# A change to a kernel

A Trainium2 kernel in raw Bass. Each change is traced through the code before it is run; then its result is given, and at the end why.

## The inputs

From the reference program:

~~~python
kernel_name = 'mk_early_fusion_d1_tok_img1024_r4_7d7561'
~~~

The reference program's inputs, by name, type and shape:

~~~text
x: float32 [32, 3, 224, 224]
txt: float32 [32, 128, 256]
L0_tok_W_embed: float32 [768, 256]
L0_tok_b_embed: float32 [256]
L0_tok_pos_embed: float32 [1, 196, 256]
L0_attn_Wq: float32 [8, 32, 32]
L0_attn_Wk: float32 [8, 32, 32]
L0_attn_Wv: float32 [8, 32, 32]
L0_attn_W1: float32 [256, 256]
L0_attn_W2: float32 [256, 256]
L0_attn_gn_w: float32 [256]
L0_attn_gn_b: float32 [256]
L0_ffn_gate_w: float32 [8, 256]
L0_ffn_w1: float32 [8, 256, 1024]
L0_ffn_w2: float32 [8, 1024, 256]
~~~

## The kernel

This version passes the check below. Parts that the changes do not touch are left out, as marked.

~~~python
from contextlib import ExitStack
import concourse.bass as bass
from concourse import mybir
F32 = mybir.dt.float32
F16 = mybir.dt.float16
U32 = mybir.dt.uint32
I32 = mybir.dt.int32
ALU = mybir.AluOpType
ACT = mybir.ActivationFunctionType
AX = mybir.AxisListType
RADD_MAX = bass.bass_isa.ReduceOp.max
P = 128
B = 32
SIDE, PATCH = 14, 16
CIN = 3
WPIX = SIDE * PATCH
NPATCH = SIDE * SIDE
NTXT = 128
S = NPATCH + NTXT
D = 256
DH = D // P
HEADS, HD = 8, 32
HPH = P // HD
HP = NPATCH // 2
CH = ((0, HP), (HP, HP), (NPATCH, NTXT))
NE, FF = 8, 1024
FO = FF // P
CAP = 2 * S // NE
PAD = CAP + 1
SIZES = (3, 4, 4, 4, 4, 4, 4, 3, 2)
NG = len(SIZES)
G = max(SIZES)
FIRST = tuple(sum(SIZES[:g]) for g in range(NG + 1))
GROUP = tuple((g, s) for g in range(NG) for s in range(SIZES[g]))
NX = NG * NE
SL = G * CAP
NC = -(-SL // P)
ROWS = NE * G
ROUNDS = (CAP + 7) // 8
NSENT = ROUNDS * 8 - CAP
RW = S + NSENT
EPS = 1e-5
GUESS = float(0x5F3759DF - 0x00400000 - 0x40000000)
JH = PATCH // 2
CI = CIN * PATCH
ES = CIN * PATCH * PATCH // P
EX = 2 * CI
LEFT = ES
XS = 2048.0
WH = DH * FF
WP = 2 * WH
NA = 3
AQ, AW = 0, 1
RQ, RV, RK, RG = 0, 1, 2, 3
NR = 5
PASSES = ((0, 0), (1, 0), (0, 1))
NH = 3
C_DQ = 0
C_MASK = C_DQ + DH * S
C_KD = C_MASK + HEADS * P
C_FULL = C_KD + HEADS
C_BD = C_FULL + DH
C_ID = C_BD + P
C_ROW = C_ID + P
ROW_SIZES = tuple(sorted(set(SIZES)))
C_ALL = C_ROW + len(ROW_SIZES)
NSMALL = DH * NE + 2 * DH
C_IDX = 3 * P
GAP = {1: 1, 2: 5, 3: 3, 4: 4, 5: 3, 6: 5, 7: 4, 8: 3, 9: 5, 10: 3, 11: 1, 12: 2}
WARM = {1: 3, 2: 10, 3: 4, 4: 7, 6: 7, 7: 5, 8: 3, 10: 9, 12: 3}
GAP_ROUTE = 6
GAP_ROUND = 4
GAP_REST = 8
MIX = ((0, 2, 0, 0, D + NE), (1, 2, D + NE, 0, P), (1, 3, D + NE, P, D + NE), (2, 3, 0, 0, D + NE))
COST = {"gather": 0.648, "mm1": 6 * 0.324, "mm2": 12 * 0.324, "back": 1.3}
def chunks(g):
    n = SIZES[g] * CAP
    return tuple((k0, min(P, n - k0)) for k0 in range(0, n, P))
def group_of(e):
    return e // NE
def on_vector(e):
    return (1, 3) if group_of(e) >= NG - 2 else (3,)
def vector_pairs(e):
    return sum(len(on_vector(k)) for k in range(e))
def fetched(e):
    return 16 * sum(SIZES[group_of(k)] for k in range(e % 2, e + 1, 2))
def pieces(e):
    return sum(len(chunks(group_of(k))) for k in range(e))
def images_before(n, half):
    return (n - half + 1) // 2
QUICK = {"mask": 3, 8: 1, 10: 2, 2: 1, "post": 1, "norm2": 1, 4: ROUNDS}
CALM = ({"mask": 3, 8: 1, 1: 1, 2: 1, "post": 1, 4: 1}, {"mask": ROUNDS})
def calm(g):
    return 0 < g and g + 1 < NG
def rounds_behind(i, where, left):
    if i < FIRST[1]:
        return None, 0
    g, s = GROUP[i][0] - 1, GROUP[i][1]
    if calm(g):
        n = CALM[s].get(where, 0) if s < 2 else 0
    else:
        n = QUICK.get(where, 0) if s == 0 else 0
    return g, min(n, left.get(g, ROUNDS))
def attention_steps():
    left, front = {}, []
    def put(gap, step, i=None, where=None):
        front.append((gap, step))
        if where is not None:
            choose(i, where)
    def choose(i, where):
        g, n = rounds_behind(i, where, left)
        for _ in range(n):
            left[g] = left.get(g, ROUNDS) - 1
            front.append((0, ("choose", g, ROUNDS - 1 - left[g])))
            if not left[g]:
                front.append((0, ("topk", g)))
    put(0, ("attn", 0, 0))
    put(0, ("norm1", 0))
    for p in (1, 2, 3, 4):
        put(GAP[p], ("attn", 0, p))
    for i in range(B):
        g, s = GROUP[i]
        more = i + 1 < B
        for p in (5, 6, 7):
            put(GAP[p], ("attn", i, p))
        if g and s == 0:
            put(0, ("turnp", g - 1))
            put(0, ("choose", g - 1, -1))
        choose(i, "mask")
        put(GAP[8], ("attn", i, 8), i, 8)
        if more:
            put(0, ("attn", i + 1, 0))
        if s == 1 and calm(g - 1):
            put(0, ("index", g - 1))
        put(GAP[9], ("attn", i, 9))
        if more:
            put(0, ("norm1", i + 1))
        put(GAP[10], ("attn", i, 10), i, 10)
        if more:
            put(GAP[1], ("attn", i + 1, 1), i, 1)
            put(GAP[2], ("attn", i + 1, 2), i, 2)
        put(0, ("post", i), i, "post")
        if more:
            put(GAP[3], ("attn", i + 1, 3))
        put(0, ("norm2", i), i, "norm2")
        if more:
            put(GAP[4], ("attn", i + 1, 4), i, 4)
        elif g:
            choose(i, 4)
        put(GAP[11], ("attn", i, 11))
        if g and s == 0 and not calm(g - 1):
            put(0, ("index", g - 1))
        put(GAP[12], ("attn", i, 12))
        if i + 1 == FIRST[g + 1]:
            put(GAP_ROUTE if g + 1 == NG else 0, ("soft", g))
    g = NG - 1
    put(GAP_ROUTE, ("turnp", g))
    put(0, ("choose", g, -1))
    for r in range(ROUNDS):
        put(GAP_ROUND, ("choose", g, r))
    put(0, ("topk", g))
    put(0, ("index", g))
    put(GAP_REST, ("rest",))
    return front
def expert_steps():
    def begin(e):
        return [("mm1", e, 0), ("mm1", e, 1)] + ([("gather", e + 1, hf) for hf in range(DH)] if (e + 1) % NE else [])
    parts, steps = [], [("gather", 0, hf) for hf in range(DH)] + begin(0)
    for e in range(NX):
        steps += [("mm1", e, 2), ("mm1", e, 3)] + ([("back", e - 1)] if e else [])
        steps += [("mm1", e, f) for f in range(4, FO)]
        halves = [[("mm2", e, dh, half) for dh in range(DH)] for half in range(2)]
        if (e + 1) % NE:
            steps += begin(e + 1) + halves[0] + halves[1]
        elif e + 1 < NX:
            parts.append(steps)
            steps = [("gather", e + 1, hf) for hf in range(DH)] + halves[0] + begin(e + 1) + halves[1]
        else:
            steps += halves[0] + halves[1] + [("back", e)]
    return parts + [steps]
def prepare_steps():
    at = {}
    def put(key, kind, n, k=None, *parts):
        for a in parts or (None,):
            at.setdefault(key, []).append((kind, n) if k is None else (kind, n, k, a))
    put(("attn", 0, 6), "reduce", 0, 0, 0, 1)
    put(("attn", 0, 6), "reduce", 0, 1, 0, 1)
    put(("attn", 0, 9), "scales", 0)
    put(("norm1", 1), "reduce", 1, 0, 0, 1)
    put(("attn", 1, 4), "hi", 0, 0, 0, 1)
    put(("attn", 1, 5), "hi", 0, 1, 0, 1)
    put(("attn", 1, 6), "lo", 0, 0, 0, 1)
    put(("attn", 1, 6), "reduce", 1, 1, 0, 1)
    put(("norm1", 2), "scales", 1)
    put(("norm1", 2), "lo", 0, 1, 0, 1)
    put(("attn", 2, 4), "hi", 1, 0, 0, 1)
    put(("attn", 2, 5), "hi", 1, 1, 0, 1)
    put(("attn", 2, 6), "lo", 1, 0, 0, 1)
    put(("norm1", 3), "lo", 1, 1, 0, 1)
    put(("attn", 3, 6), "reduce", 2, 0, 0, 1)
    put(("attn", 3, 6), "reduce", 2, 1, 0, 1)
    for n in range(2, NE):
        e = n - 1
        if n > 2:
            put(("mm2", e - 2, 1, 0), "reduce", n, 0, 0)
            put(("mm2", e - 2, 1, 1), "reduce", n, 0, 1)
            put(("mm1", e - 1, 4), "reduce", n, 1, 0)
            put(("mm1", e - 1, 6), "reduce", n, 1, 1)
        put(("mm1", e, 1), "scales", n)
        put(("mm2", e - 1, 0, 0), "hi", n, 0, 0)
        put(("mm2", e - 1, 0, 1), "hi", n, 0, 1)
        put(("mm1", e, 2), "lo", n, 0, 0)
        put(("mm1", e, 2), "hi", n, 1, 0)
        put(("mm1", e, 3), "lo", n, 0, 1)
        put(("mm1", e, 4), "hi", n, 1, 1)
        put(("mm1", e, 5), "lo", n, 1, 0)
        put(("mm1", e, 7), "lo", n, 1, 1)
    return at
def opens(step):
    if step[0] != "attn" or GROUP[step[1]][0] == 0 or GROUP[step[1]][1] != 1:
        return step[0] == "rest"
    return step[2] == (12 if calm(GROUP[step[1]][0] - 1) else 7)
def with_exponentials(steps):
    merged, owed, ready = [], None, False
    for step in steps:
        if owed is not None and step == ("turnp", owed):
            merged += ([("prob", owed)] if ready else [("exp", owed), ("prob", owed)])
            owed, ready = None, False
        merged.append(step)
        if step[0] == "soft" and 2 <= step[1]:
            owed, ready = step[1], False
        elif step[0] == "soft":
            merged += [("exp", step[1]), ("prob", step[1])]
        elif owed is not None and not ready and step[0] == "mm1" and step[2] == (3 if owed == NG - 2 else 1):
            merged.append(("exp", owed))
            ready = True
        elif owed is not None and ready and step[0] == "attn":
            merged.append(("prob", owed))
            owed, ready = None, False
    return merged
def plan():
    front, parts, at = attention_steps(), expert_steps(), prepare_steps()
    steps, back, share, done, spent = [], [], 0.0, 0.0, 0.0
    def put(step):
        steps.append(step)
        steps.extend(at.get(step, []))
    for k, (gap, step) in enumerate(front):
        done += gap
        while back and spent + COST[back[0][0]] / 2 <= share * done:
            spent += COST[back[0][0]]
            put(back.pop(0))
        put(step)
        if opens(step):
            for left in back:
                put(left)
            back, ahead = parts.pop(0), front[k + 1:]
            stop = next((n + 1 for n, (_, later) in enumerate(ahead) if opens(later)), len(ahead))
            done, spent = 0.0, 0.0
            share = sum(COST[b[0]] for b in back) / max(1.0, sum(gap for gap, _ in ahead[:stop]))
    for left in back:
        put(left)
    return with_exponentials(steps)
def build(nc, x, txt, We, be, pos, Wq, Wk, Wv, W1, W2, gnw, gnb, gate, w1, w2, const, out):
    ctx = ExitStack()
    with ctx:
        def sb(name, shape, dt=F32):
            return ctx.enter_context(nc.sbuf_tensor(name, shape, dt))
        sems = []
        def sem(name):
            h = ctx.enter_context(nc.semaphore(name))
            sems.append(h)
            return h
        wscr = nc.dram_tensor("w_split", (NE, 2, P, WP), F16, kind="Internal").ap()
        scr_x = [nc.dram_tensor(f"x_split{k}", (G * S, 2 * D), F16, kind="Internal").ap() for k in range(3)]
        scr_slot = nc.dram_tensor("choice_slot", (ROWS * CAP, 2), F32, kind="Internal").ap()
        out_rows = out.rearrange("b s d -> (b s) d")
        cst = sb("cst", [P, C_ALL])
        dq = cst[:, C_DQ:C_MASK].rearrange("p (h s) -> p h s", h=DH)
        mask = cst[:, C_MASK:C_KD].rearrange("p (h n) -> p h n", h=HEADS)
        kd = cst[:, C_KD:C_FULL]
        full = cst[:, C_FULL:C_BD]
        bd = cst[:, C_BD:C_ID]
        ident = cst[:, C_ID:C_ROW]
        ident16 = sb("ident16", [P, P], F16)
        we = sb("we", [P, ES, D])
        posb = sb("posb", [P, 2, D])
        aw = sb("aw", [P, 2, NA, DH, P], F16)
        vsum = sb("vsum", [P, DH])
        wv = sb("wv", [P, DH, P])
        w2g = sb("w2g", [P, DH, D + NE])
        undo = sb("undo", [P, 4])
        gn = sb("gn", [P, 2, DH])
        gateT = sb("gateT", [P, DH, NE])
# ... lines 294 to 341 left out
        val = sb("val", [ROWS, 2, RW])
        top = sb("top", [ROWS, ROUNDS * 8])
        topi = sb("topi", [ROWS, ROUNDS * 8], U32)
        pack = sb("pack", [ROWS, CAP, 2])
        xhl = sb("xhl", [P, 2, 3, 2, D], F16)
# ... lines 347 to 358 left out
        def half_of(n, k):
            return raw[(2 * n + k) % 4]
        def hidden(e):
            n = SIZES[group_of(e)] * CAP
            return h1[:, e % 2, :, :, :].rearrange("p k f n -> p (k f n)")[:, 0:2 * FO * n]\
                .rearrange("p (k f n) -> p k f n", k=2, f=FO)
        def split_half(n, k, part):
            return wr[:, n % 2, k, part, :].rearrange("p (a b) -> p a b", a=2)
# ... lines 367 to 377 left out
        pa = ctx.enter_context(nc.psum_tensor("pa", [P, 4, 512], F32))
        pf = ctx.enter_context(nc.psum_tensor("pf", [P, 4, 512], F32))
        turned = pf[:, 0:2, 0:G * PAD].bitcast(F16).rearrange("p b (k s n) -> p b k s n", k=2, s=G)
        def taken(e, hf):
            n = SIZES[group_of(e)]
            return xin[:, e % 2, hf, :, 0:n * CAP].rearrange("p k (s n) -> p k s n", s=n)
# ... lines 384 to 397 left out
        mm = [sem("mm_" + n) for n in names]
        (M_EMB, M_XT, M_Q, M_G, M_ST, M_SA, M_SB, M_RET, M_ROW, M_RT, M_W2, M_NEAR) = mm
        m_wT, c_wT, m_fold = sem("mm_wT"), sem("c_wT"), sem("mm_fold")
        c_gate, m_w2T, c_w2T, m_w2G, c_w2G = (sem(n) for n in ("c_gate", "mm_w2T", "c_w2T", "mm_w2gate", "c_w2gate"))
        c_h, c_st, c_mv, c_rs, c_xh = (sem("c_" + n) for n in ("h", "st", "mv", "rs", "xh"))
        c_xThi, c_xT, c_q, c_k, c_rT, c_kt, c_th, c_s2, c_s2b, c_state = (
            sem("c_" + n) for n in ("xT_hi", "xT", "q", "k", "rT", "kt", "th", "s2", "s2b", "state"))
        c_scA, c_scB, c_sq, c_ss, c_rg, c_rn, c_oT, c_h2 = (
            sem("c_" + n) for n in ("scA", "scB", "sq", "ss", "rg", "rn", "oT", "h2"))
        c_st2, c_mv2, c_rs2, c_nb2, c_xs, c_hi, c_lo, c_std, c_near, c_far, c_lg = (
            sem("c_" + n) for n in ("st2", "mv2", "rs2", "nb2", "xs", "hi", "lo", "std", "near", "far", "lg"))
        c_soft, c_exp, c_prob, m_pT, c_val, c_top, c_pick, m_iT, c_idx = (
            sem("c_" + n) for n in ("soft", "exp", "prob", "pT", "val", "top", "pick", "iT", "idx"))
        m_g, c_g, c_slout, c_gs = sem("mm_gather"), sem("c_gather"), sem("c_slout"), sem("c_gs")
# ... lines 412 to 417 left out
        def patches(t, j, c):
            rows = SIDE // 2
            return t[:, rows * c:rows * (c + 1), :].rearrange("p a (b j) -> p a b j", j=PATCH)[:, :, :, j]
        n_x = 16 * 2 * (CIN + 2)
        def gains(e):
            return e + 1 if e < NE else NE + group_of(e)
        steps = plan()
        with nc.Block(no_gpsimd_drain=True) as block:
            @block.sync
            def _(sp):
                def load_image(i):
                    def rows(c, shift):
                        return x[i, c].rearrange("(a i) w -> i a w", i=PATCH)[:, :, shift:WPIX]
                    for half in range(2):
                        for c in range(CIN):
                            q = CI * half + PATCH * c
                            sp.dma_start(xt[q:q + PATCH, :, 0:WPIX - JH * half], rows(c, JH * half)).then_inc(d_x, 16)
                        q = EX + PATCH * half
                        sp.dma_start(xt[q:q + PATCH, :, :], rows(half, 0)).then_inc(d_x, 16)
                        sp.dma_start(xe[q:q + PATCH, :, 0:WPIX - JH * half], rows(2, JH * half)).then_inc(d_x, 16)
                def load_text(i):
                    sp.dma_start(h[:, i % 2, 2, :], txt[i]).then_inc(d_h[i % 2], 16)
                def load_raw(n, k):
                    dst = half_of(n, k)
                    for a in range(2):
                        if k == 0:
                            sp.dma_start(dst[:, a, :], w1[n, P * a:P * (a + 1), :]).then_inc(d_raw[(2 * n + k) % 4], 16)
                        else:
                            sp.dma_start(dst[:, a, :].rearrange("p (o d) -> p o d", d=D),
                                         w2[n, FF // 2 * a:FF // 2 * (a + 1), :].rearrange("(o p) d -> p o d", p=P))\
                                .then_inc(d_raw[(2 * n + k) % 4], 16)
# ... lines 449 to 472 left out
                for step in steps:
# ... lines 474 to 483 left out
                    elif step[0] == "attn" and step[2] == 11:
                        i = step[1]
                        g, s = GROUP[i]
                        sp.wait_ge(c_hi, i + 1)
                        sp.wait_ge(c_lo, i + 1)
# ... lines 489 to 495 left out
                        sp.dma_start(rows[NPATCH:S],
                                     xhl[:, i % 2, 2, :, :].rearrange("p k d -> p (k d)")).then_inc(d_xh[i % 2], 16)
                    elif step[0] == "post":
                        i = step[1]
                        sp.wait_ge(c_h2, i + 1)
# ... lines 501 to 521 left out
            def _(pe):
                def embed(i):
                    if i == 0:
                        pe.wait_ge(d_we, 16 * 6)
                    pe.wait_ge(d_x, n_x * (i + 1))
                    pe.wait_ge(c_xe, i + 1)
                    for c in range(2):
                        for j in range(ES):
                            last = pe.matmul(pa[0:HP, 0, D * c:D * (c + 1)], patches(xt, j, c), we[:, j, :],
                                             start=j == 0, stop=j == ES - 1)
                    last.then_inc(M_EMB, 1)
                def turn(src, dst, bank):
                    for hf in range(DH):
                        for c, (t0, n) in enumerate(CH):
                            last = pe.transpose(dst[:, bank + hf, t0:t0 + n], src[0:n, c, P * hf:P * (hf + 1)],
                                                ident[0:n, 0:n])
                    return last
# ... lines 539 to 554 left out
                def turn_output_weights():
                    pe.wait_ge(s_v, 4)
                    for hf in range(DH):
                        for dh in range(DH):
                            o = P * (DH * hf + dh)
                            last = pe.transpose(pf[:, 0, o:o + P], w2g[:, hf, P * dh:P * (dh + 1)], ident)
                    last.then_inc(m_w2T, 1)
                def fold_gate():
                    pe.wait_ge(c_w2T, 1)
                    for hf in range(DH):
                        for dh in range(DH):
                            last = pe.matmul(pf[:, 0, NE * hf:NE * (hf + 1)], w2T[:, DH * hf + dh, :], gateT[:, dh, :],
                                             start=dh == 0, stop=dh == DH - 1)
                    last.then_inc(m_w2G, 1)
                def project_q(i):
                    pe.wait_ge(c_k, i + 1)
                    if i == 0:
                        pe.wait_ge(c_ready, 1)
                    for n, (wp, xp) in enumerate(PASSES):
                        if xp:
                            pe.wait_ge(c_xT, i + 1)
                        for hf in range(DH):
                            last = pe.matmul(pa[:, hf, 0:S], aw[:, wp, AQ, hf, :], xT[:, xp, hf, :],
                                             start=n == 0, stop=n == 2, skip_group_check=True)
                    last.then_inc(M_Q, 1)
                def gated(i):
                    pe.wait_ge(c_q, i + 1)
                    for m in range(2):
                        for hf in range(DH):
                            for k, (wp, xp) in enumerate(PASSES):
                                last = pe.matmul(pa[:, m, 0:S], aw[:, wp, AW + m, hf, :], xT[:, xp, hf, :],
                                                 start=hf == 0 and k == 0, stop=hf == DH - 1 and k == 2)
                    last.then_inc(M_G, 1)
                def state(i):
                    pe.wait_ge(c_kt, i + 1)
                    pe.wait_ge(c_s2, i + 1)
                    for hf in range(DH):
                        for c in range(2):
                            o = P * (2 * hf + c)
                            last = pe.matmul(pa[:, 0, o:o + P], kt[0:HP, c, P * hf:P * (hf + 1)],
                                             xh[0:HP, c, P * hf:P * (hf + 1)], start=True, stop=True)
                    last.then_inc(M_ST, 1)
                def scores(c, place):
                    t0, n = CH[c]
                    for head in range(HEADS):
                        hf, r = head // HPH, head % HPH
                        a = slice(HD * r, HD * (r + 1))
                        o = 256 * place + P * hf
                        last = pe.matmul(pa[0:n, r, o:o + n], kT[a, hf, t0:t0 + n], qT[a, hf, t0:t0 + n],
                                         start=True, stop=True)
                    return last
# ... lines 606 to 612 left out
                                      start=c == 1, stop=False, skip_group_check=True)
                    for c, (t0, n) in enumerate(CH):
                        for head in range(HEADS):
                            hf, r = head // HPH, head % HPH
                            last = pe.matmul(pa[HD * r:HD * (r + 1), hf, t0:t0 + n],
                                             xh[0:n, c, HD * head:HD * (head + 1)], sc[0:n, c, head, 0:n],
                                             start=False, stop=True, skip_group_check=True)
                    last.then_inc(M_RET, 1)
                def rows(i):
                    g, s = GROUP[i]
                    pe.wait_ge(c_rT, i + 1)
                    if g and s == 0:
                        pe.wait_ge(c_val, g)
                    for c, (t0, n) in enumerate(CH):
                        bank, o = (2, D * c) if c < 2 else (3, 0)
                        for hf in range(DH):
                            last = pe.matmul(pa[0:n, bank, o + P * hf:o + P * (hf + 1)], rT[:, hf, t0:t0 + n],
                                             wv[:, hf, :], start=True, stop=True)
                        if c:
                            last.then_inc(M_ROW, 1)
                def mix(i):
                    pe.wait_ge(c_oT, i + 1)
                    if i == 0:
                        pe.wait_ge(c_w2G, 1)
                    for c, bank, o, d0, d1 in MIX:
                        t0 = CH[c][0]
                        for hf in range(DH):
                            last = pe.matmul(pa[:, bank, o:o + d1 - d0], oT[:, hf, t0:t0 + P], w2g[:, hf, d0:d1],
                                             start=hf == 0, stop=hf == DH - 1)
                    last.then_inc(M_W2, 1)
                def route_near(i):
                    pe.wait_ge(c_xT, i + 1)
                    if i == 0:
                        pe.wait_ge(c_gate, 4)
                    else:
                        pe.wait_ge(c_far, i)
                    for c, (t0, _) in enumerate(CH):
                        o = 2 * NE * c
                        for k, (xp, m) in enumerate(((0, 2 * NE), (1, NE))):
                            for hf in range(DH):
                                last = pe.matmul(pa[:, 3, o:o + m], xT[:, xp, hf, t0:t0 + P],
                                                 gate16[:, hf, :, :].rearrange("p k e -> p (k e)")[:, 0:m],
                                                 start=k == 0 and hf == 0, stop=k == 1 and hf == DH - 1,
                                                 skip_group_check=True)
                    last.then_inc(M_NEAR, 1)
                def keep_clock(n):
                    for _ in range(n):
                        pe.matmul(pf[:, 3, 0:4 * P], ident16[:, :], ident16[:, :].unsqueeze(1).broadcast_to([P, 4, P]),
                                  start=True, stop=True)
                def attention(i, p):
                    if p == 0:
                        if i == 0:
                            fold_weights()
                        embed(i)
                    elif p == 1:
                        pe.wait_ge(c_xh, i + 1)
                        turn(xh, pa, 0).then_inc(M_XT, 1)
                        if i == 0:
                            turn_output_weights()
                    elif p == 2:
                        project_q(i)
                    elif p == 3:
                        gated(i)
                        route_near(i)
                        if i == 0:
                            fold_gate()
                    elif p == 4:
                        state(i)
                    elif p == 5:
                        pe.wait_ge(c_state, 2 * i + 1)
                        pe.wait_ge(c_near, i + 1)
                        g, s = GROUP[i]
                        if g and s == 1 and not calm(g - 1):
                            pe.wait_ge(c_idx, g)
                        scores(0, 0)
                        scores(1, 1).then_inc(M_SA, 1)
                    elif p == 6:
                        pe.wait_ge(c_scA, i + 1)
                        scores(2, 0).then_inc(M_SB, 1)
                    elif p == 7:
                        retain(i)
                    elif p == 8:
                        rows(i)
                    elif p == 9:
                        pe.wait_ge(c_rn, 2 * i + 2)
                        turn(rn, pa, 2).then_inc(M_RT, 1)
                    elif p == 10:
                        mix(i)
                def turn_choice(g):
                    pe.wait_ge(c_prob, g + 1)
                    for c, (t0, n) in enumerate(CH):
                        last = pe.transpose(pa[0:NE * SIZES[g], 3, t0:t0 + n], prob[0:n, c, 0:NE * SIZES[g]],
                                            ident[0:n, 0:n])
                    last.then_inc(m_pT, 1)
                def turn_index(g):
                    pe.wait_ge(c_pick, g + 1)
                    if calm(g):
                        pe.wait_ge(c_rn, 2 * FIRST[g + 1] + 4)
                    elif g + 1 < NG:
                        pe.wait_ge(c_near, FIRST[g + 1] + 2)
                    else:
                        pe.wait_ge(c_far, B)
                    n = NE * SIZES[g]
                    pe.transpose(pa[0:CAP, 3, C_IDX:C_IDX + n], pack[0:n, :, 0], ident[0:n, 0:n]).then_inc(m_iT, 1)
                def gather(e, hf):
                    g = group_of(e)
                    if hf == 0:
                        pe.wait_ge(d_gath[e % 2], fetched(e))
                    if e % NE:
                        pe.wait_ge(c_gelu, FO * (e - 1) + hf + 1)
                    elif e:
                        pe.wait_ge(c_gelu, FO * e - 1 + hf)
                    for part in range(2):
                        for s in range(SIZES[g]):
                            o = D * part + P * hf
                            last = pe.transpose(turned[:, hf, part, s, 0:CAP], xg[0:CAP, e % 2, s, o:o + P],
                                                ident16[0:CAP, 0:CAP])
                    last.then_inc(m_g, 1)
                def first(e, f):
                    m, n = FO * e + f, SIZES[group_of(e)] * CAP
                    if f == 0:
                        pe.wait_ge(c_g, DH * (e + 1))
                        if e < NE:
                            pe.wait_ge(p_lo, 4 * e + 2)
                        else:
                            pe.wait_ge(d_w[0][e % 2], 16 * ((e - NE) // 2 + 1))
                    if f in (2, 3) and (e + 1) % NE:
                        pe.wait_ge(c_g, DH * (e + 1) + f - 1)
                    if m >= 2:
                        pe.wait_ge(c_gelu, m - 1)
                    k = 0
                    for hf in range(DH):
                        for wp, xp in ((0, 0), (1, 0), (0, 1)):
                            o = FF * hf + P * f
                            last = pe.matmul(pf[:, m % 2, 0:n], wr[:, e % 2, 0, wp, o:o + P], xin[:, e % 2, hf, xp, 0:n],
                                             start=k == 0, stop=k == 5)
                            k += 1
                    last.then_inc(m_1, 1)
                def second(e, dh, half):
                    n = SIZES[group_of(e)] * CAP
                    if dh == 0 and half == 0:
                        if e < NE:
                            pe.wait_ge(p_lo, 4 * e + 4)
                        else:
                            pe.wait_ge(d_w[1][e % 2], 16 * ((e - NE) // 2 + 1))
                        if e:
                            pe.wait_ge(c_y, pieces(e))
                        pe.wait_ge(c_hl, 4 * e + 2)
                    if dh == 0 and half == 1:
                        pe.wait_ge(c_hl, 4 * e + 4)
                    k = 3 * FO // 2 * half
                    for f in range(FO // 2 * half, FO // 2 * (half + 1)):
                        for wp, hp in PASSES:
                            o = D * f + P * dh
                            last = pe.matmul(pf[:, 2 + dh, 0:n], wr[:, e % 2, 1, wp, o:o + P],
                                             hidden(e)[:, hp, f, :], start=k == 0, stop=k == 3 * FO - 1)
                            k += 1
                    if half:
                        last.then_inc(m_2, 1)
                def turn_back(e):
                    pe.wait_ge(c_yT, e + 1)
                    for c, (k0, n) in enumerate(chunks(group_of(e))):
                        bank, o = (2, D * c) if c < 2 else (3, 0)
                        for dh in range(DH):
                            last = pe.transpose(pf[0:n, bank, o + P * dh:o + P * (dh + 1)], yT[:, dh, k0:k0 + n],
                                                ident)
                    last.then_inc(m_b, 1)
                first_window = next(k for k, step in enumerate(steps) if opens(step))
                for k, step in enumerate(steps):
                    if step[0] == "attn":
                        if k <= first_window:
                            keep_clock(WARM.get(step[2], 0))
                        attention(*step[1:])
                    elif step[0] == "turnp":
                        turn_choice(step[1])
                    elif step[0] == "index":
                        turn_index(step[1])
                    elif step[0] == "gather":
# ... lines 791 to 798 left out
            def _(act):
                def load_weights(e, k):
                    if e < NE or e >= NX:
                        return
                    if e < NE + 2:
                        act.wait_ge(p_out[e % 2], 32 * (NE // 2))
                    act.dma_start(wr[:, e % 2, k, :, :].rearrange("p a b -> p (a b)"), wscr[e % NE, k])\
                        .then_inc(d_w[k][e % 2], 16)
# ... lines 807 to 830 left out
                def take_left(i):
                    def col(t, j):
                        return t[EX:P, :, :].rearrange("p a (b j) -> p a b j", j=PATCH)[:, :, :, j:j + 2]
                    act.wait_ge(d_x, n_x * (i + 1))
                    act.copy(col(xt, 0), col(xt, LEFT))
                    act.copy(col(xt, 2), col(xt, JH + LEFT))
                    act.copy(col(xt, 4), col(xe, LEFT)).then_inc(c_xe, 1)
# ... lines 838 to 864 left out
                def leading_rows(i):
                    act.wait_ge(c_nb2, i + 1)
                    if i:
                        act.wait_ge(c_lo, i)
                    for c in range(3):
                        last = act.activation(xs[:, c, :], h2[:, i % 2, c, :], ACT.Identity, bias=nb2[:, c:c + 1],
                                              scale=rs2[:, c:c + 1])
                    last.then_inc(c_xs, 1)
                    act.wait_ge(c_xs, i + 1)
                    if i >= 2:
                        act.wait_ge(d_xh[i % 2], 32 * (i // 2))
                    act.copy(xhl[:, i % 2, :, 0, :], xs[:, :, :]).then_inc(c_hi, 1)
                def first(e, f):
# ... lines 878 to 883 left out
                    if f == FO - 1:
                        load_weights(e + 2, 0)
                    if f % 2 and f // 2 not in on_vector(e):
                        act.wait_ge(c_gelu, m + 1)
                        if f == 1 and e >= 2:
# ... lines 889 to 891 left out
                def second(e):
                    n = SIZES[group_of(e)] * CAP
                    if e:
                        act.wait_ge(m_b, e)
                    for dh in range(DH):
                        act.wait_ge(m_2, DH * e + dh + 1)
                        last = act.copy(yT[:, dh, 0:n], pf[:, 2 + dh, 0:n])
                    last.then_inc(c_yT, 1)
                    load_weights(e + 2, 1)
                def weigh(e):
                    act.wait_ge(m_b, e + 1)
                    act.wait_ge(c_gs, gains(e))
                    if e >= 2:
                        act.wait_ge(d_scat, 16 * pieces(e - 1))
                    for c, (k0, n) in enumerate(chunks(group_of(e))):
                        bank, o = (2, D * c) if c < 2 else (3, 0)
                        act.activation(y[0:n, e % 2, c, :], pf[0:n, bank, o:o + D], ACT.Copy,
                                       scale=gs[0:n, group_of(e) % 2, e % NE, c:c + 1]).then_inc(c_y, 1)
# ... lines 910 to 912 left out
                for k, step in enumerate(steps):
                    if late is not None and (k <= first_window or step[0] in ("mm2", "norm2", "rest")
                                             or step[0] == "soft" and not calm(step[1])):
                        leading_rows(late)
                        late = None
# ... lines 918 to 942 left out
            def _(dve):
                def measure(src, stats, means, n, c_stats, c_means):
                    for c in range(3):
                        last = dve.bn_stats(stats[:, c, :], src[:, c, :])
                    last.then_inc(c_stats, 1)
                    dve.wait_ge(c_stats, n)
                    for c in range(3):
                        last = dve.bn_aggr(means[:, c, :], stats[:, c, :])
                    last.then_inc(c_means, 1)
# ... lines 952 to 970 left out
                def normalise(src, means, scale, out_, done):
                    for c in range(3):
                        last = dve.tensor_scalar(out_[:, c, :], src[:, c, :], means[:, c, 0:1], scale[:, c:c + 1],
                                                 ALU.subtract, ALU.mult)
                    last.then_inc(done, 1)
# ... lines 976 to 1035 left out
                def score_mask(c, place):
                    n = CH[c][1]
                    src = pa[0:n, :, 256 * place:256 * (place + 1)].rearrange("p r (h n) -> p r h n", h=2)[:, :, :, 0:n]
                    dst = sc[0:n, c, :, 0:n].rearrange("p (h r) n -> p r h n", h=2)
                    m = mask[0:n, :, 0:n].rearrange("p (h r) n -> p r h n", h=2)
                    return dve.tensor_tensor(dst, src, m, ALU.mult)
                def attention(i, p):
# ... lines 1043 to 1090 left out
                    elif p == 8:
# ... lines 1092 to 1098 left out
                        for k, (c0, c1, n) in enumerate(((0, 2, HP), (2, 3, NTXT))):
                            dve.tensor_tensor(
                                rn[0:n, c0:c1, :].rearrange("p c (h e) -> p c h e", h=HEADS),
                                pa[0:n, 2 + k, 0:D * (c1 - c0)].rearrange("p (c h e) -> p c h e", h=HEADS, e=HD),
                                rg[0:n, HEADS * c0:HEADS * c1].rearrange("p (c h) -> p c h", h=HEADS)
                                .unsqueeze(3).broadcast_to([n, c1 - c0, HEADS, HD]), ALU.mult).then_inc(c_rn, 1)
                    elif p == 9:
                        dve.wait_ge(M_RT, i + 1)
                        dve.wait_ge(c_s2b, i + 1)
                        for hf in range(DH):
# ... lines 1109 to 1111 left out
                def take_near(i):
                    dve.scalar_tensor_tensor(std[:, :], va[:, :], ung, rs[:, :], ALU.mult, ALU.mult).then_inc(c_std, 1)
                    dve.wait_ge(M_NEAR, i + 1)
                    dve.tensor_reduce(near[:, :, :], pa[:, 3, 0:6 * NE].rearrange("p (c k e) -> p c e k", c=3, k=2),
                                      AX.X, ALU.add).then_inc(c_std, 1)
                    dve.wait_ge(c_std, 2 * i + 2)
                    dve.tensor_tensor(near[:, :, :], near[:, :, :], std[:, :].unsqueeze(2).broadcast_to([P, 3, NE]),
                                      ALU.mult).then_inc(c_near, 1)
                def first_norm(i):
                    dve.wait_ge(c_mv, i + 1)
                    inverse_root(mv[:, :, 1], va[:, :], rt[:, 0:3], rs[:, :], 1.0, 1.0, 9 * i, c_rs)
                    normalise(h[:, i % 2, :, :], mv, rs, xh, c_xh)
                def post(i):
                    dve.wait_ge(M_W2, i + 1)
                    if i >= 2:
# ... lines 1127 to 1129 left out
                    dve.tensor_tensor(h2[0:HP, i % 2, 1, :].rearrange("p (b d) -> p b d", b=2),
                                      pa[0:HP, 2:4, D + NE:D + NE + P],
                                      h[0:HP, i % 2, 1, :].rearrange("p (b d) -> p b d", b=2), ALU.add)
                    dve.tensor_tensor(h2[:, i % 2, 2, :], pa[:, 3, 0:D], h[:, i % 2, 2, :], ALU.add)\
                        .then_inc(c_h2, 1)
                    dve.wait_ge(c_near, i + 1)
                    dve.tensor_tensor(far[:, 1, :], pa[:, 3, D + NE + P:2 * D + 2 * NE - P], near[:, 1, :], ALU.add)
                    dve.tensor_tensor(far[:, 0:3:2, :], pa[:, 2:4, D:D + NE], near[:, 0:3:2, :], ALU.add)\
                        .then_inc(c_far, 1)
                    dve.wait_ge(c_h2, i + 1)
                    measure(h2[:, i % 2, :, :], st2, mv2, i + 1, c_st2, c_mv2)
                def second_norm(i):
                    dve.wait_ge(c_mv2, i + 1)
                    if i:
                        dve.wait_ge(c_xs, i)
                    inverse_root(mv2[:, :, 1], va2[:, :], rt[:, 0:3], rs2[:, :], 1.0, XS, 9 * i, c_rs2)
                    dve.wait_ge(c_far, i + 1)
                    dve.tensor_tensor(lg[:, :, :, GROUP[i][1]], far[:, :, :],
                                      rs2[:, :].unsqueeze(2).broadcast_to([P, 3, NE]), ALU.mult).then_inc(c_lg, 1)
                    dve.scalar_tensor_tensor(nb2[:, :], mv2[:, :, 0], -1.0, rs2[:, :], ALU.mult, ALU.mult)\
                        .then_inc(c_nb2, 1)
                def softmax(g):
                    n = SIZES[g]
                    dve.wait_ge(c_lg, FIRST[g + 1])
                    dve.tensor_reduce(lmax[:, :, 0:n], lg[:, :, :, 0:n].rearrange("p c e s -> p c s e"), AX.X, ALU.max)\
                        .then_inc(c_soft, 1)
                    dve.wait_ge(c_soft, 4 * g + 1)
                    dve.tensor_tensor(ldif[:, :, :, 0:n], lg[:, :, :, 0:n],
                                      lmax[:, :, 0:n].unsqueeze(2).broadcast_to([P, 3, NE, n]), ALU.subtract)\
                        .then_inc(c_soft, 1)
                def probabilities(g):
                    n = SIZES[g]
                    dve.wait_ge(c_exp, g + 1)
                    dve.tensor_reduce(lsum[:, :, 0:n], lexp[:, :, :, 0:n].rearrange("p c e s -> p c s e"), AX.X, ALU.add)\
                        .then_inc(c_soft, 1)
                    dve.wait_ge(c_soft, 4 * g + 3)
                    dve.reciprocal(lrec[:, :, 0:n], lsum[:, :, 0:n]).then_inc(c_soft, 1)
                    dve.wait_ge(c_soft, 4 * g + 4)
                    dve.tensor_tensor(prob[:, :, 0:NE * n].rearrange("p c (e s) -> p c e s", e=NE), lexp[:, :, :, 0:n],
                                      lrec[:, :, 0:n].unsqueeze(2).broadcast_to([P, 3, NE, n]), ALU.mult)\
                        .then_inc(c_prob, 1)
                def choose(g, r):
                    n = NE * SIZES[g]
                    if r < 0:
                        dve.wait_ge(m_pT, g + 1)
                        dve.tensor_copy(val[0:n, 0, 0:S], pa[0:n, 3, 0:S]).then_inc(c_val, 1)
                        dve.wait_ge(c_val, g + 1)
                    else:
                        m = 3 * (ROUNDS * g + r)
                        k = slice(8 * r, 8 * r + 8)
                        src, dst = val[0:n, 0 if r == 0 else 1, :], val[0:n, 1, :]
                        if r:
                            dve.wait_ge(c_top, m)
                        dve.max(top[0:n, k], src).then_inc(c_top, 1)
                        dve.wait_ge(c_top, m + 1)
                        dve.max_index(topi[0:n, k], top[0:n, k], src).then_inc(c_top, 1)
                        dve.match_replace(dst, top[0:n, k], src, -1.0).then_inc(c_top, 1)
                def chosen(g):
                    n = NE * SIZES[g]
                    if g:
                        dve.wait_ge(d_c2, 16 * g)
                    dve.wait_ge(c_top, 3 * ROUNDS * (g + 1))
                    row = C_ROW + ROW_SIZES.index(SIZES[g])
                    dve.tensor_copy(pack[0:n, :, 1], top[0:n, NSENT:])
                    dve.tensor_scalar(pack[0:n, :, 0], topi[0:n, NSENT:], cst[0:n, row:row + 1], None, ALU.add)\
                        .then_inc(c_pick, 1)
                def index(g):
                    n = NE * SIZES[g]
                    dve.wait_ge(m_iT, g + 1)
                    if calm(g):
                        dve.wait_ge(M_RT, FIRST[g + 1] + 2)
                    if g >= 2:
                        for k in range(2):
                            dve.wait_ge(d_gath[k], fetched(NE * (g - 2) + NE - 2 + k))
                    dve.tensor_copy(idx[:, g % 2, 0:n], pa[0:CAP, 3, C_IDX:C_IDX + n]).then_inc(c_idx, 1)
                def place(g):
                    dve.wait_ge(d_tail, 16 * pieces(NE * (g + 1)) // NE)
                    if g >= 2:
                        dve.wait_ge(d_scat, 16 * pieces(NE * (g - 1)))
                    dve.tensor_scalar(slout[:, g % 2, :, :], slot[:, g % 2, :, :, 0], float(FIRST[g] * S), None, ALU.add)\
                        .then_inc(c_slout, 1)
                    if g:
                        dve.tensor_tensor(gs[:, g % 2, :, :], slot[:, g % 2, :, :, 1],
                                          wsc[:, :, 2:3].broadcast_to([P, NE, NC]), ALU.mult).then_inc(c_gs, 1)
                def gathered(e, hf):
                    dve.wait_ge(m_g, DH * e + hf + 1)
                    dve.tensor_copy(taken(e, hf), turned[:, hf, :, 0:SIZES[group_of(e)], 0:CAP]).then_inc(c_g, 1)
                def split(e, f):
                    q, k, n = (FO * e + f) // 2, f // 2, SIZES[group_of(e)] * CAP
                    hi, pair = hidden(e)[:, 0, f - 1:f + 1, :], h1f[:, q % NH, :, 0:n]
                    scale = wsc[:, e % NE, 1:2]
                    if k in on_vector(e):
                        if k != 3 and e >= 2:
                            dve.wait_ge(m_2, DH * (e - 1))
                        dve.wait_ge(c_gelu, 2 * q + 2)
                        dve.tensor_scalar(hi, pair, scale, None, ALU.mult).then_inc(c_hd, 1)
                        dve.wait_ge(c_hd, vector_pairs(e) + on_vector(e).index(k) + 1)
                    else:
                        dve.wait_ge(c_hh, FO // 2 * e - vector_pairs(e) + k - sum(j < k for j in on_vector(e)) + 1)
                    dve.scalar_tensor_tensor(hidden(e)[:, 1, f - 1:f + 1, :], pair, scale, hi, ALU.mult, ALU.subtract)\
                        .then_inc(c_hl, 1)
                def prepare_reduce(n, k, a):
                    if n >= 2:
                        dve.wait_ge(p_amr, n - 1)
                    j = 2 * n + k
                    dve.wait_ge(d_raw[j % 4], 32 * (j // 4 + 1))
                    o = 2 * a + k
                    last = dve.tensor_reduce(am[:, n % 2, o:o + 1], half_of(n, k)[:, a, :], AX.X, ALU.max,
                                             apply_absolute_value=True)
                    if k and a:
                        last.then_inc(p_am, 1)
                def prepare_scales(n):
                    dve.wait_ge(p_amr, n + 1)
                    if n >= 2:
                        for k in range(2):
                            dve.wait_ge(p_hi[k], 2 * (n - 1))
                    dve.scalar_tensor_tensor(amc[:, :], amr[:, 0:2], 1e-18, amr[:, 2:4], ALU.max, ALU.max).then_inc(p_sc, 1)
                    dve.wait_ge(p_sc, 4 * n + 1)
                    dve.tensor_scalar(pw[:, :].bitcast(I32), amc[:, :].bitcast(I32), 0x7F800000, None,
                                      ALU.bitwise_and).then_inc(p_sc, 1)
                    dve.wait_ge(p_sc, 4 * n + 2)
                    dve.reciprocal(pinv[:, :], pw[:, :]).then_inc(p_sc, 1)
                    dve.wait_ge(p_sc, 4 * n + 3)
                    dve.tensor_scalar(wscale[:, n % 2, :], pinv[:, :], 2.0 ** 14, None, ALU.mult)
                    dve.tensor_scalar(wsc[:, n, 0:1], pw[:, 0:1], 2.0 ** -14 / XS, None, ALU.mult)
                    dve.tensor_scalar(wsc[:, n, 1:2], pinv[:, 0:1], 2.0 ** 6, None, ALU.mult)
                    dve.scalar_tensor_tensor(wsc[:, n, 2:3], pw[:, 0:1], 2.0 ** -20, pw[:, 1:2], ALU.mult, ALU.mult)\
                        .then_inc(p_sc, 1)
                def prepare_lo(n, k, a):
                    dve.wait_ge(p_sc, 4 * n + 4)
                    dve.wait_ge(p_hi[k], 2 * n + a + 1)
                    dve.scalar_tensor_tensor(split_half(n, k, 1)[:, a, :], half_of(n, k)[:, a, :],
                                             wscale[:, n % 2, k:k + 1], split_half(n, k, 0)[:, a, :],
                                             ALU.mult, ALU.subtract).then_inc(p_lo, 1)
                def gain_first(e):
                    if e == 0:
                        dve.wait_ge(d_tail, 16 * len(chunks(0)))
                    dve.wait_ge(p_sc, 4 * e + 4)
                    dve.tensor_scalar(gs[:, 0, e, :], slot[:, 0, e, :, 1], wsc[:, e, 2:3], None, ALU.mult).then_inc(c_gs, 1)
                dve.memset(aw32[:, RQ:RK + 1, :, :], 0.0).then_inc(c_zero, 1)
                dve.memset(h[:, :, 0:2, :], 0.0)
                dve.memset(h2[:, :, :, :], 0.0)
                dve.memset(sq[:, :, :], 0.0)
# ... lines 1273 to 1282 left out
                for step in steps:
                    if owed is not None and step[0] in ("gather", "mm1", "mm2"):
                        split(*owed)
                        owed = None
                    if step[0] == "attn":
                        attention(*step[1:])
                    elif step[0] == "norm1":
                        first_norm(step[1])
                    elif step[0] == "post":
                        post(step[1])
                    elif step[0] == "norm2":
                        second_norm(step[1])
                    elif step[0] == "gather":
# ... lines 1296 to 1304 left out
                    elif step[0] == "topk":
                        chosen(step[1])
                    elif step[0] == "index":
                        index(step[1])
                    elif step[0] == "mm2" and step[2:] == (0, 0):
                        if step[1] % NE == 0:
# ... lines 1311 to 1320 left out
            def _(pool):
# ... lines 1322 to 1337 left out
                def decay_keys(i):
                    if i == 0:
                        pool.wait_ge(d_cst, 16)
                    pool.wait_ge(c_xh, i + 1)
                    if i:
                        pool.wait_ge(M_ST, i)
                    pool.tensor_tensor(
                        kt[0:HP, :, :].rearrange("p c (h e) -> p c h e", h=HEADS),
                        xh[0:HP, 0:2, :].rearrange("p c (h e) -> p c h e", h=HEADS),
                        kd[0:HP, :].unsqueeze(1).unsqueeze(3).broadcast_to([HP, 2, HEADS, HD]), ALU.mult).then_inc(c_kt, 1)
                def fetch(e):
                    g = group_of(e)
                    if e % NE == 0:
                        pool.wait_ge(c_idx, g + 1)
                        for k in range(2):
                            pool.wait_ge(d_xh[k], 32 * images_before(FIRST[g + 1], k))
                    if e >= 2:
                        pool.wait_ge(m_g, DH * (e - 1))
# ... lines 1356 to 1361 left out
                def add_back(e):
                    g = group_of(e)
                    if e % NE == 0:
                        pool.wait_ge(c_slout, g + 1)
                        for k in range(2):
                            pool.wait_ge(d_out[k], 32 * images_before(FIRST[g + 1], k))
                    pool.wait_ge(c_y, pieces(e + 1))
                    if e:
# ... lines 1370 to 1375 left out
                for step in steps:
                    if step[0] == "attn":
                        attention(*step[1:])
                    elif step[0] == "norm1":
                        decay_keys(step[1])
                    elif step[0] == "index":
                        fetch(NE * step[1])
                        fetch(NE * step[1] + 1)
# ... lines 1384 to 1419 left out
_INS = ["x", "txt", "L0_tok_W_embed", "L0_tok_b_embed", "L0_tok_pos_embed", "L0_attn_Wq", "L0_attn_Wk",
        "L0_attn_Wv", "L0_attn_W1", "L0_attn_W2", "L0_attn_gn_w", "L0_attn_gn_b", "L0_ffn_gate_w",
        "L0_ffn_w1", "L0_ffn_w2"]
def kernel(**inputs):
# ... lines 1424 to 1429 left out
    for name, a in [(n, inputs[n]) for n in _INS] + [("constants", constants())]:
        a = _np.ascontiguousarray(a)
        arrays[f"in_{name}_dram"] = a
        args.append(nc.dram_tensor(f"in_{name}_dram", a.shape, _mybir.dt.from_np(a.dtype), kind="ExternalInput").ap())
    args.append(nc.dram_tensor("out_dram", (B, S, D), F32, kind="ExternalOutput").ap())
# ... lines 1435 to 1438 left out
~~~

## The check

Each version is built for the chip and then run in the instruction-level simulator with its race detector on. The run must end, and the outputs must be finite and agree with the reference within bounds. A version can fail by a data race, a semaphore race, a deadlock, NaN or inf, wrong values, a read of memory that it has not written, or a refusal by the build. The simulator fills memory that was never written with NaN and refuses most reads of bytes that still belong to an earlier tile. The race detector takes semaphore waits and drains, with what follows from them, as order. Queue order serves between TensorE's matmuls and transposes, except in the row-tile case below; on another engine it does not order a compute instruction's write after an earlier compute instruction's read, whatever the distance. It also counts as data races, when nothing orders them, two engines on one PSUM bank and 32-partition quadrant, reads included; two matmuls from different row tiles of one tiling mode into one bank and quadrant; and two Pool instructions in which different Q7 cores both read or both write the same 16 partitions, the cores being counted from each operand's start partition. A wait on an engine's compute instruction covers its earlier compute instructions. Most reads of SBUF or PSUM bytes last written under another tensor's name are refused, padding included.

## Change 1, to the kernel above

~~~diff
--- before.py
+++ after.py
@@ -88,7 +88,7 @@
     return sum(len(chunks(group_of(k))) for k in range(e))
 def images_before(n, half):
     return (n - half + 1) // 2
-QUICK = {"mask": 3, 8: 1, 10: 2, 2: 1, "post": 1, "norm2": 1, 4: ROUNDS}
+QUICK = {"mask": ROUNDS}
 CALM = ({"mask": 3, 8: 1, 1: 1, 2: 1, "post": 1, 4: 1}, {"mask": ROUNDS})
 def calm(g):
     return 0 < g and g + 1 < NG
@@ -130,7 +130,7 @@
         put(GAP[8], ("attn", i, 8), i, 8)
         if more:
             put(0, ("attn", i + 1, 0))
-        if s == 1 and calm(g - 1):
+        if g and s == (1 if calm(g - 1) else 0):
             put(0, ("index", g - 1))
         put(GAP[9], ("attn", i, 9))
         if more:
@@ -148,8 +148,6 @@
         elif g:
             choose(i, 4)
         put(GAP[11], ("attn", i, 11))
-        if g and s == 0 and not calm(g - 1):
-            put(0, ("index", g - 1))
         put(GAP[12], ("attn", i, 12))
         if i + 1 == FIRST[g + 1]:
             put(GAP_ROUTE if g + 1 == NG else 0, ("soft", g))
@@ -219,7 +217,7 @@
 def opens(step):
     if step[0] != "attn" or GROUP[step[1]][0] == 0 or GROUP[step[1]][1] != 1:
         return step[0] == "rest"
-    return step[2] == (12 if calm(GROUP[step[1]][0] - 1) else 7)
+    return step[2] == (12 if calm(GROUP[step[1]][0] - 1) else 5)
 def with_exponentials(steps):
     merged, owed, ready = [], None, False
     for step in steps:
@@ -681,9 +679,6 @@
                     elif p == 5:
                         pe.wait_ge(c_state, 2 * i + 1)
                         pe.wait_ge(c_near, i + 1)
-                        g, s = GROUP[i]
-                        if g and s == 1 and not calm(g - 1):
-                            pe.wait_ge(c_idx, g)
                         scores(0, 0)
                         scores(1, 1).then_inc(M_SA, 1)
                     elif p == 6:
@@ -709,7 +704,7 @@
                     if calm(g):
                         pe.wait_ge(c_rn, 2 * FIRST[g + 1] + 4)
                     elif g + 1 < NG:
-                        pe.wait_ge(c_near, FIRST[g + 1] + 2)
+                        pe.wait_ge(c_rn, 2 * FIRST[g + 1] + 2)
                     else:
                         pe.wait_ge(c_far, B)
                     n = NE * SIZES[g]
@@ -1198,6 +1193,8 @@
                     dve.wait_ge(m_iT, g + 1)
                     if calm(g):
                         dve.wait_ge(M_RT, FIRST[g + 1] + 2)
+                    elif g + 1 < NG:
+                        dve.wait_ge(M_RT, FIRST[g + 1] + 1)
                     if g >= 2:
                         for k in range(2):
                             dve.wait_ge(d_gath[k], fetched(NE * (g - 2) + NE - 2 + k))
~~~

### Trace

1. Hunks in order.
 - `QUICK` becomes `{"mask": ROUNDS}`: the place of the top-k rounds for a non-calm group that sits behind another.
 - `index` placement: `g and s == (1 if calm(g - 1) else 0)`, after `("attn", i + 1, 0)` and before `("attn", i, 9)`.
 - The old `index` after p 11 is dropped.
 - `opens`: the non-calm window opens at p 5 and not p 7. This moves `first_window`, `keep_clock` and the expert steps.
 - PE p 5: the wait on `c_idx` is dropped.
 - `turn_index`: the wait on `c_near` 5 becomes `c_rn`, `2 * FIRST[g + 1] + 2`. PSUM `pa` bank 3.
 - DVE `index`: a new wait on `M_RT`, `FIRST[g + 1] + 1`.

2. Which groups are touched? `calm(g)` is `0 < g and g + 1 < NG` with NG = 9, so only 0 and 8 are not calm. `rounds_behind` uses `GROUP[i][0] - 1`, at most 7, so `QUICK` serves group 0 alone; group 8 goes through the tail of `attention_steps`. FIRST[1] = 3, so everything happens at image 3 (g = 1, s = 0).

3. Are all rounds done before `topk` and `index`? CAP = 2*324/8 = 81, ROUNDS = 11, NSENT = 7. At image 3 the order is p 7, turnp 0, choose(0,-1), then `choose(i, "mask")`: min(11, 11) = 11 rounds, left falls to 0, and `("topk", 0)` is appended. Then attn(3,8), attn(4,0), index 0, attn(3,9). Later calls get 0 from `QUICK.get`, so nothing is repeated. At image 4 (s = 1) calm(0) is false and n = 0. The count of rounds is exact, and m = 3*(11*0 + r) still matches `c_top`.

4. Is `index` emitted once per group? g = 0 fails `g`. g = 1: s must be 0, image 3. g = 2..8: calm(g - 1) is true for 1..7, s must be 1, as before. Group 8 has two images, so s = 1 exists. Group 8's own index stays in the tail. One each.

5. `turn_index(0)` on PE waits for `c_pick` 1 and `c_rn` 2*3+2 = 8. DVE p 8 adds two to `c_rn` per image, so image 3 ends at 8. On the DVE queue `topk` 0 and attn(3,8) both precede index 0, so PE's waits are met by steps in front of DVE's own wait on `m_iT`. `rows(3)` needs `c_val` 1, given by choose(0,-1), also earlier. No cycle between those two.

6. Does the transpose land on live data? It writes `pa[0:81, 3, 384:408]` (n = 8*3 = 24, C_IDX = 384). Bank 3 last held `rows(3)` output, read by the two `rn` instructions; `c_rn` 8 orders both reads, and the earlier copy to `val` is ordered by `c_val`. Other readers of the row sums feed `rg`, partly left out. `embed(4)` in front of it uses bank 0 only. No TensorE write meets an engine read here on the printed lines.

7. Next on PE is p 9: `pe.wait_ge(c_rn, 2 * i + 2)` = 8, then `turn(rn, pa, 2)` writing banks 2 and 3, columns 0 to 323. Disjoint from 384..407, and the Trainium skill's PSUM page says first_mm clears bits, not data, so the indices survive. Both are TensorE, so queue order serves.

8. Would DVE read bank 3 while that turn writes it? `m_iT` 1 alone would leave this open. The new line `dve.wait_ge(M_RT, FIRST[g + 1] + 1)` asks for 4. `M_RT` rises once per image at p 9, so image 3 gives 4. PE reaches p 9 of image 3 with no wait on anything DVE does after index 0. The branch is needed, present, and its number is right; no deadlock from it.

9. After the removal of the `c_idx` wait at p 5, which write could overrun the read? The next PE write to bank 3 after p 9 is `mix(3)`, with bank 3 columns up to 400, overlapping 384. It opens with `pe.wait_ge(c_oT, i + 1)`, 4. DVE's p 9 (increment partly left out) comes after `index` on the DVE queue, and a wait on an engine's compute instruction covers its earlier compute instructions. So the copy to `idx` is complete before `mix(3)`, and therefore before `scores` of image 4 at p 5. The removed wait is replaced by this chain.

10. Pool at index 0: `fetch(0)` waits for `c_idx` 1 and `d_xh` at 32*2 (images 0 and 2) and 32*1 (image 1). The stores of image 2 sit at SP's attn(2,11), waiting for `c_hi` 3 and `c_lo` 3. ACT runs `leading_rows(2)` at the step after it is set, as long as `k <= first_window`; image 2 is before attn(4,5). Could Pool itself owe `c_lo` 3 later than index 0? The producer of `c_lo` is left out. Image 2's p 11 and p 12 steps are emitted before attn(3,5), so if it belongs to those steps it is in front. This remains a small uncertainty: index 0 is earlier than before by the span from p 9 to p 11 of image 3.

11. Other Pool order: decay_keys(4) follows index 0. Does `c_idx` 1 need it? It needs M_RT 4, `c_rn` 8 and `embed(4)`; kt of image 4 is used at attn(4,4). No cycle.

12. `opens` at p 5: g = 1, s = 1, so attn(4,5). Eight windows plus `rest` consume nine parts; `expert_steps` gives eight plus one. The first expert step cannot precede attn(4,5), which is well after index 0 at image 3. `gather(0, hf)` waits for `d_gath[0]` 48, from `fetch(0)`. `first(0, 0)` waits for `p_lo` 2; both `lo` parts of expert 0 are placed by norm1(2). `reduce` 2 sits at attn(3,6). The rest of the preparation of experts 2 to 7 hangs on expert steps, whose order among themselves is unchanged.

13. `keep_clock` writes `pf` bank 3. It now ends at attn(4,5), where WARM has no entry 5; image 4's p 6 and p 7 bursts vanish. Nothing reads that output, and expert matmuls use `pf` only afterwards.

14. ACT's late rule: norm2(3) precedes attn(4,4), attn(3,11), attn(3,12) and attn(4,5), so `leading_rows(3)` still has an early step. Image 4 is after the window before and after the change, so it keeps the mm2/norm2 rule.

15. SP's handling of `topk` is partly left out; at its earlier place it waits on `c_pick` 1, which depends on choices already in front. `pack`'s first use has no earlier reader. `idx` slot 0 is first written here, so no reuse wait is due for g = 0.

16. Weighing: no operand, shape or engine is new. The riskiest access is the DVE read of `pa` bank 3 beside `turn(rn, pa, 2)`; `M_RT` 4 closes one side and `c_oT` 4 in `mix` the other. The residual risk is a Pool cycle over `c_lo` in unseen lines. The forecast is a pass.

Verdict before the run: it passes the check (chance of passing: 82 in 100).

### Result

The version passed the check.

## Why change 1 passed

A near version deadlocked:

~~~text
DeadlockException: Deadlock detected!
simulate(): machine quiescent with 53 timeline(s) still parked — deadlock:
  core 0 I-15577: parked on SemWait { wait: SyncWait { sync_type: semaphore, id: 135, ant_name: Some("mm_xT"), wait_mode: sem_ge_imm, wait_value: Some(5), wait_reg: None }, receive_overhead_ns: 8 }
  core 0 I-1628: parked on SemWait { wait: SyncWait { sync_type: semaphore, id: 185, ant_name: Some("c_near"), wait_mode: sem_ge_imm, wait_value: Some(5), wait_reg: None }, receive_overhead_ns: 29 }
[cut]
~~~

From that version to this one:

~~~diff
--- before.py
+++ after.py
@@ -218,5 +218,5 @@
     if step[0] != "attn" or GROUP[step[1]][0] == 0 or GROUP[step[1]][1] != 1:
         return step[0] == "rest"
-    return step[2] == (12 if calm(GROUP[step[1]][0] - 1) else 4)
+    return step[2] == (12 if calm(GROUP[step[1]][0] - 1) else 5)
 def with_exponentials(steps):
     merged, owed, ready = [], None, False
@@ -680,7 +680,4 @@
                         pe.wait_ge(c_state, 2 * i + 1)
                         pe.wait_ge(c_near, i + 1)
-                        g, s = GROUP[i]
-                        if g and s == 1 and not calm(g - 1):
-                            pe.wait_ge(c_idx, g)
                         scores(0, 0)
                         scores(1, 1).then_inc(M_SA, 1)
@@ -708,5 +705,5 @@
                         pe.wait_ge(c_rn, 2 * FIRST[g + 1] + 4)
                     elif g + 1 < NG:
-                        pe.wait_ge(c_near, FIRST[g + 1] + 2)
+                        pe.wait_ge(c_rn, 2 * FIRST[g + 1] + 2)
                     else:
                         pe.wait_ge(c_far, B)
@@ -1197,4 +1194,6 @@
                     if calm(g):
                         dve.wait_ge(M_RT, FIRST[g + 1] + 2)
+                    elif g + 1 < NG:
+                        dve.wait_ge(M_RT, FIRST[g + 1] + 1)
                     if g >= 2:
                         for k in range(2):
~~~

`index` for group 0 now stands at image 3, after `("attn", i + 1, 0)` and before `("attn", i, 9)`. A TensorE wait there can be met only by work already in front of it on that queue, or by other engines that do not need later TensorE work.

The line that keeps this is `pe.wait_ge(c_rn, 2 * FIRST[g + 1] + 2)`, value 8. DVE reaches it at p 8 of image 3, adding two per image.

The near version waited for `c_near` at `FIRST[g + 1] + 2`, which is 5. The fifth increment comes from `take_near(4)`, which waits for `M_NEAR` 5. `route_near(4)` gives that in p 3 of image 4, behind `turn_index(0)` on the same TensorE queue, so the queue waits on itself.

The message fits: `mm_xT` 5 is owed by p 1 of image 4, also behind it, so of the printed waits for `c_near` 5 only `turn_index(0)` can be the parked one: p 5 of image 4 and `post(4)` both come after that p 1. The rule comes from the code's queue order, with the message as witness.

The next risk is PSUM: `turn(rn, pa, 2)` writes bank 3 while DVE copies the indices. `dve.wait_ge(M_RT, FIRST[g + 1] + 1)`, value 4, orders the copy after that turn, and `c_oT` 4 holds back `mix(3)`. Dropping that wait alone was not run.

On a chip. No chip run of this version is shown, and a pass in the simulator leaves that open.

The trace in hindsight. The forecast was right. Step 5 decided it: `c_rn` 8 is met by DVE p 8 of image 3, in front of DVE's own wait on `m_iT`. It did not spell out that the old `c_near` 5 would hang at the new place, which the near run shows. Steps 8 and 9 close the PSUM side.

Step 6 has both `rn` instructions read bank 3; by `pa[0:n, 2 + k, ...]` the first reads bank 2 and only the second reads bank 3, and `c_rn` 8 covers that read all the same.

Step 9, "bank 3 columns up to 400": the last column `mix` writes there is 399 (264 + 136 - 1); the overlap, 384 to 399, stands.

Steps 10, 14 and 15 leaned on left-out lines: who gives `c_lo`, when `late` is set, and what SP waits for at `topk`. Step 9 also rested on the partly left-out `c_oT` increment. The pass settles the doubt of a Pool cycle over `c_lo` for this build.

To carry over. When a step moves earlier in an in-order queue, recount each wait inside it: find which step gives the awaited increment and whether that step, or one it needs, now stands behind the wait on the same queue. Then recheck what ordered its PSUM bank against the steps it now sits beside.
